# A change to a kernel

A Trainium2 kernel in raw Bass. Each change is traced through the code before it is run; then its result is given, and at the end why.

## The kernel

This version passes the check below. Parts that the changes do not touch are left out, as marked.

~~~python
from contextlib import ExitStack
import concourse.bass as bass
from concourse import mybir
F32 = mybir.dt.float32
BF16 = mybir.dt.bfloat16
I32 = mybir.dt.int32
ALU = mybir.AluOpType
ACT = mybir.ActivationFunctionType
AX = mybir.AxisListType
N, E, D = 6250, 106250, 96
DE32 = 32
COPIES = (0, 64, 96)
PART_AT = (0, 64, 96)
P = 128
QT = 4
Q = QT * P
CT = 4 * QT
CHUNK = CT * P
PAIRS = -(-E // (2 * CHUNK))
# ... lines 20 to 25 stand in the diff
NT = GT * GROUPS
# ... lines 27 to 34 stand in the diff
EPS = 1e-5
SLOPE = 0.01
PASSES = 6
EDGE32, EDGE17, PLAIN = "edge32", "edge17", "plain"
KIND = [EDGE32, EDGE32, EDGE17, PLAIN, PLAIN, PLAIN]
IS_MAX = [True, True, False, False, False, False]
HISTOGRAM = {0: "dst", 3: "src"}
def gnn_kernel(nc, x_nodes, x_t, src_t, dst_t, dst_now, dst_before, ea17_t, ea32_t, ea17_rows, ea32_rows,
               w_l0_msg1, w_l0_root1, w_l0_edge1, w_l0_msg2, w_l0_root2, w_l0_edge2,
               w_edge_in, b_edge_in, w_edge_out, w_self, w_neigh, w_l3, out):
    tables = [nc.dram_tensor(f"table{p}", [NP, D], F32).ap() for p in range(PASSES)]
    rows = nc.dram_tensor("scanned_rows", [EP + 1, D], F32).ap()
    keep_sum_d = nc.dram_tensor("keep_sum_d", [1, EP], BF16).ap()
    keep_max_d = nc.dram_tensor("keep_max_d", [1, EP], BF16).ap()
    ordered = nc.dram_tensor("ordered", [EP, ROW], F32).ap()
    ordered_ea = {EDGE32: nc.dram_tensor("ordered_ea32_t", [DE32, EP], F32).ap(),
                  EDGE17: nc.dram_tensor("ordered_ea17_t", [DE32, EP], F32).ap()}
# ... lines 52 to 58 stand in the diff
    bn_dim = nc.vector.BN_STATS_DIM
    ctx = ExitStack()
    with ctx:
        def sb(name, shape, dt=F32):
            return ctx.enter_context(nc.sbuf_tensor(name, shape, dt))
        def sem(name):
            return ctx.enter_context(nc.semaphore(name))
        src_ix = sb("src_ix", [P, 2, CT], I32)
        gath = sb("gath", [P, 2, CT, D])
        ea = sb("ea", [P, 2, CHUNK])
        parts = sb("parts", [P, 2, CHUNK], BF16)
        w_in = sb("w_in", [P, D])
        w_parts = [sb(f"w_parts{n}", [P, D], BF16) for n in range(3)]
# ... lines 72 to 78 stand in the diff
        x_sb = sb("x_sb", [P, NT, D])
        r_sb = sb("r_sb", [P, NT, D])
        agg = sb("agg", [P, 2, GT, D])
        node = sb("node", [P, 2, GT, D])
        node_t = sb("node_t", [D + 1, 2, GN])
        y = sb("y", [P, 2, GT, D])
        v = sb("v", [P, 2, GT, D])
        sq = sb("sq", [P, GT, D])
        moments = sb("moments", [P, GT, bn_dim])
        mean_var = sb("mean_var", [P, 2, GT, 2])
        rstd = sb("rstd", [P, GT])
        eps = sb("eps", [P, 1])
        dev = sb("dev", [P, 2, GT])
        end_ix = sb("end_ix", [P, 2, GT], I32)
        ends = sb("ends", [P, NT], I32)
        ids = sb("ids", [P, 2, TILES], I32)
        part = sb("part", [P, TILES], I32)
        lo = {k: sb(f"lo_{k}", [P, TILES], BF16) for k in ("dst", "src")}
        hi = {k: sb(f"hi_{k}", [P, TILES], BF16) for k in ("dst", "src")}
        flag = sb("flag", [P, TILES])
        keep_s = sb("keep_s", [P, TILES], BF16)
        keep_m = sb("keep_m", [P, TILES], BF16)
# ... lines 101 to 109 left out
        ident = sb("ident", [P, P])
        upper = sb("upper", [P, P])
        ones = sb("ones", [P, P])
        iota_i = sb("iota_i", [P, P], I32)
# ... lines 114 to 116 left out
        unordered = sb("unordered", [P, 1], I32)
        edge_row = sb("edge_row", [P, ROW])
        edge_col = sb("edge_col", [2 * DE32, P])
        dst_all = sb("dst_all", [P, P], I32)
# ... lines 121 to 129 left out
        to = sb("to", [P, 1], I32)
        minus_one = sb("minus_one", [1, 1], I32)
        W = {}
        FIRST_USED = ("msg1", "root1")
        loads = [("msg1", w_l0_msg1), ("root1", w_l0_root1), ("edge1", w_l0_edge1),
                 ("msg2", w_l0_msg2), ("root2", w_l0_root2), ("edge2", w_l0_edge2),
                 ("edge_in_b", b_edge_in), ("edge_out", w_edge_out),
                 ("self", w_self), ("neigh", w_neigh), ("l3", w_l3)]
        for name, ap in loads:
            W[name] = sb(f"w_{name}", list(ap.shape))
        banks = ctx.enter_context(nc.psum_tensor("banks", [P, 8, 512], F32))
        back_ps = [banks[:, b, 0:QT * D] for b in (0, 1)]
        w_ps = [banks[:, b, 0:QT * D] for b in (2, 3)]
        turn_ps = [banks[0:D, b, :] for b in (4, 5)]
# ... lines 144 to 147 left out
        one_lo_ps, edge_col_ps = banks[:, 2, 0:P], banks[0:2 * DE32, 2, 0:P]
        place_ps, count_ps = banks[:, 3, 0:NT], banks[:, 4, 0:NT]
        node_turn_ps = banks[0:D, 2:4, :].rearrange("p b c -> p (b c)")[:, 0:GN]
        y_ps = [banks[:, b, 0:GF] for b in (4, 5)]
        r_ps = [banks[:, b, 0:GF] for b in (6, 7)]
# ... lines 153 to 172 left out
        s_weights = sem("s_weights")
        s_more_weights = sem("s_more_weights")
        s_ids = sem("s_ids")
        s_seq = sem("s_seq")
        s_const = sem("s_const")
        s_split = sem("s_split")
# ... lines 179 to 184 stand in the diff
        s_gath = [sem(f"s_gath{k}") for k in range(8)]
        s_hid_ps = sem("s_hid_ps")
        s_hid = sem("s_hid")
        s_part = [sem(f"s_part{n}") for n in range(3)]
        s_rest = [sem(f"s_rest{n}") for n in range(2)]
        s_w_in = sem("s_w_in")
        s_w_parts = sem("s_w_parts")
        s_w = sem("s_w")
        s_msg = sem("s_msg")
        s_turn = sem("s_turn")
        s_scan = sem("s_scan")
        s_back = sem("s_back")
        s_evac = sem("s_evac")
        s_rows = [sem(f"s_rows{b}") for b in (0, 1)]
# ... lines 199 to 201 left out
        s_deg = sem("s_deg")
        s_prefix = sem("s_prefix")
        s_ends = sem("s_ends")
# ... lines 205 to 211 stand in the diff
        s_node = in_parts("s_node", 1, 2, 6)
        s_nturn = in_parts("s_nturn", 1, 2, 3, 6)
        s_nt = in_parts("s_nt", 1, 2, 3, 6)
        s_mm = in_parts("s_mm", 0, 1, 2, 3, 6)
        s_copied = in_parts("s_copied", 0, 1, 2, 3, 6)
        s_y = in_parts("s_y", 0, 1, 3, 4, 5, 6)
# ... lines 218 to 223 stand in the diff
                pair(i, False, False)
            pair(PAIRS - 1, False, True)
        def over_groups(eng, *stages):
            def step(i, b, known):
                for stage, lag in stages:
                    g = 2 * i + b - lag if known else None
                    if not known or 0 <= g < GROUPS:
                        stage(i + (b - lag) // 2, (b - lag) % 2, known and g < 2)
            for s in range(4):
                step(s // 2, s % 2, True)
            with eng.Fori(2, GPAIRS) as i:
                step(i, 0, False)
                step(i, 1, False)
            for s in range(GROUPS, GROUPS + max(lag for _, lag in stages)):
                step(s // 2, s % 2, True)
        def under(i, k, n):
            return type(i) is int and 8 * i + k < n
        def of_group(table, i, b):
            return table[:, bass.ds((2 * i + b) * GT, GT), :]
        def spread(table, i, b):
            return table[:, bass.ds((2 * i + b) * GT, GT)].unsqueeze(2).to_broadcast([P, GT, D])
# ... lines 245 to 264 stand in the diff
                with sp.Fori(0, TILES) as t:
                    sp.wait_ge(o_tile, t + 1)
                    sp.sem_inc(s_passed, 1)
                    tile = bass.ds(P * t, P)
                    sp.dma_start(edge_row[:, 0:DE32], ea32_rows[tile, :]).then_inc(o_load, 16)
                    sp.dma_start(edge_row[:, DE32:2 * DE32], ea17_rows[tile, :]).then_inc(o_load, 16)
                    sp.dma_start(dst_all[:, :], dst_seq[0:1, tile].to_broadcast([P, P])).then_inc(o_load, 16)
                sp.wait_ge(o_tile, TILES + 1)
                sp.dma_start(ordered_dst[0:1].unsqueeze(0), minus_one[:, :]).then_inc(o_out, 16)
                with sp.Fori(0, TILES) as t:
# ... lines 275 to 278 left out
                    tile = bass.ds(P * t, P)
# ... lines 280 to 282 left out
                    sp.dma_start(ordered_ea[EDGE32][:, tile], edge_col[0:DE32, :]).then_inc(o_out, 16)
                    sp.dma_start(ordered_ea[EDGE17][:, tile], edge_col[DE32:2 * DE32, :]).then_inc(o_out, 16)
                    sp.dma_start(ordered_dst[bass.ds(P * t + 1, P)].unsqueeze(1),
                                 edge_row[:, DST_AT:DST_AT + 1].bitcast(I32)).then_inc(o_out, 16)
                sp.wait_ge(o_ids, TILES + 1)
                sp.dma_start(ordered_src, ids[:, 1, :]).then_inc(o_out, 16)
                sp.wait_ge(o_out, 16 + 48 * TILES + 16)
                sp.dma_start(part[:, :], ordered_dst[1:1 + EP].rearrange("(p n) -> p n", p=P)).then_inc(s_seq, 16)
                sp.dma_start(flag[:, :].bitcast(I32), ordered_dst[0:EP].rearrange("(p n) -> p n", p=P)).then_inc(s_seq, 16)
            def load_edges(to, given, ordered_here, done):
                sp.sem_inc(s_passed, 1)
                with sp.If(out_of_order > 0):
                    sp.dma_start(to, ordered_here).then_inc(done, 16)
                with sp.Else():
                    sp.dma_start(to, given).then_inc(done, 16)
# ... lines 298 to 301 left out
            for p in range(PASSES):
                edge_src = {EDGE32: ea32_t, EDGE17: ea17_t}.get(KIND[p])
                keep_d = keep_max_d if IS_MAX[p] else keep_sum_d
# ... lines 305 to 324 stand in the diff
                        sp.dma_start(keep[:, b, :], keep_d[0:1, at].to_broadcast([D, CHUNK])).then_inc(s_keep[b], 16)
                over_pairs(sp, loads_of_pair)
                n = p + 1
                if p == 0:
                    over_groups(sp, (store_y(n, tables_v[1]), 0))
                elif p == 1:
                    def store_node(i, b, first):
                        sp.wait_ge(s_node[n], 2 * i + b + 1)
                        sp.dma_start(of_group(tables_v[2], i, b), node[:, b, :, :]).then_inc(s_table[n][b], 16)
                    over_groups(sp, (store_node, 0))
                elif p < 5:
                    def store_r(i, b, first):
                        sp.wait_ge(s_y[n], 2 * i + b + 1)
                        sp.dma_start(of_group(tables_v[p + 1], i, b), of_group(r_sb, i, b)).then_inc(s_table[n][b], 16)
                    over_groups(sp, (store_r, 0))
                else:
                    over_groups(sp, (store_y(n, out_v), 0))
            for b in (0, 1):
                sp.wait_ge(s_table[PASSES][b], 16 * GPAIRS)
        @block.gpsimd
        def _(pool):
            pool.memset(ident[:, :], 1.0)
# ... lines 347 to 349 left out
            pool.iota(iota_i[:, :], [[1, P]], base=0, channel_multiplier=0).then_inc(s_const, 1)
            pool.drain()
            pool.tensor_copy(iota_b[:, :], iota_i[:, :]).then_inc(s_const, 1)
            pool.affine_select(out=ident[:, :], in_=ident[:, :], compare_op=ALU.is_equal, fill=0.0, base=0,
                               pattern=[[-1, P]], channel_multiplier=1).then_inc(s_const, 1)
            pool.affine_select(out=upper[:, :], in_=upper[:, :], compare_op=ALU.is_ge, fill=0.0, base=0,
# ... lines 356 to 358 left out
            with pool.If(out_of_order > 0):
# ... lines 360 to 362 left out
                with pool.Fori(0, TILES) as t:
                    pool.wait_ge(o_to, t + 1)
                    pool.sem_inc(s_passed, 1)
                    pool.indirect_dma_start(ordered[:, :], bass.IndirectOffsetOnAxis(ap=to[:, 0:1], axis=0),
# ... lines 367 to 369 left out
            for p in range(PASSES):
                for b in (0, 1):
                    pool.wait_ge(s_table[p][b], 16 * GPAIRS)
                def gather_pair(i, first, last):
                    for b in (0, 1):
                        pool.wait_ge(s_ix[b], 16 * (PAIRS * p + i + 1))
                        for k in range(4):
                            if not first:
                                q = QUARTERS * p + 8 * i + 4 * b + k - 7
                                pool.wait_ge(s_turn if KIND[p] == PLAIN else s_msg, q)
                            pool.sem_inc(s_passed, 1)
                            for t in range(QT * k, QT * k + QT):
                                pool.indirect_dma_start(
                                    gath[:, b, t, :], None, tables[p][:, :],
                                    bass.IndirectOffsetOnAxis(ap=src_ix[:, b, t:t + 1], axis=0),
                                ).then_inc(s_gath[4 * b + k], 16)
# ... lines 386 to 392 stand in the diff
                    if not first:
                        pool.wait_ge({2: s_nturn, 5: s_node}.get(p, s_agg_used)[n], 2 * i + b - 1)
                    pool.tensor_copy(end_ix[:, b, :], ends[:, bass.ds((2 * i + b) * GT, GT)]).then_inc(s_end_ix[n], 1)
                    pool.wait_ge(s_end_ix[n], 2 * i + b + 1)
                    pool.sem_inc(s_passed, 1)
                    for t in range(GT):
                        pool.indirect_dma_start(
                            agg[:, b, t, :], None, rows[:, :],
                            bass.IndirectOffsetOnAxis(ap=end_ix[:, b, t:t + 1], axis=0),
                        ).then_inc(s_agg[n][b], 16)
                over_groups(pool, (gather_ends, 0))
        @block.tensor
# ... lines 405 to 434 stand in the diff
                pe.wait_ge(s_copied[0], GROUPS)
                with pe.Fori(0, QUARTERS) as q:
                    pe.wait_ge(o_hot, q + 1)
                    for t in range(QT):
                        m = pe.matmul(hist_ps, hot_lo[:, 0, t, :], hot_hi[:, 0, t, :], start=t == 0, stop=t == QT - 1)
# ... lines 440 to 443 left out
                with pe.Fori(0, TILES) as t:
                    pe.wait_ge(o_one, t + 1)
                    pe.transpose(one_lo_ps, one_lo[:, :], ident[:, :]).then_inc(o_turn, 1)
                    pe.matmul(count_ps, one_lo[:, :], one_hi[:, :], start=True, stop=True)
                    pe.wait_ge(o_turned, t + 1)
                    pe.matmul(place_ps, one_lo_t[:, :], place[:, :], start=True, stop=True).then_inc(o_found, 1)
                with pe.Fori(0, TILES) as t:
# ... lines 451 to 456 stand in the diff
                if p < 3:
                    pe.wait_ge(s_copied[p], GROUPS)
                def hidden(i, k):
                    b, at = k // 4, k % 4 * Q
                    if at == 0:
                        pe.wait_ge(s_part[2], 2 * i + b + 1)
                    if not under(i, k, 2):
                        pe.wait_ge(s_hid, 8 * i + k - 1)
                    for n in range(3):
                        m = pe.matmul(hid_ps[k % 2], w_parts[n][:, :], parts[:, b, at:at + Q],
                                      start=n == 0, stop=n == 2)
                    m.then_inc(s_hid_ps, 1)
                def edge_rows(i, k):
                    b, at = k // 4, k % 4 * Q
                    if not under(i, k, 2):
                        pe.wait_ge(s_msg, base + 8 * i + k - 1)
                    if KIND[p] == EDGE17:
                        pe.wait_ge(s_hid, 8 * i + k + 1)
                    elif at == 0:
                        pe.wait_ge(s_ea[b], 16 * (PAIRS * p + i + 1))
                    for t in range(QT):
                        if KIND[p] == EDGE17:
                            lhs, w = hid[:, k % 2, t * P:(t + 1) * P], W["edge_out"]
                        else:
                            lhs, w = ea[0:DE32, b, at + t * P:at + (t + 1) * P], W["edge1" if p == 0 else "edge2"]
                        m = pe.matmul(w_ps[k % 2][:, t * D:(t + 1) * D], lhs, w[:, :], start=True, stop=True)
                    m.then_inc(s_w, 1)
                def turn(i, k):
                    if KIND[p] == PLAIN:
                        pe.wait_ge(s_gath[k], 16 * QT * (PAIRS * p + i + 1))
                    else:
                        pe.wait_ge(s_msg, base + 8 * i + k + 1)
                    if not under(i, k, 2):
                        pe.wait_ge(s_scan, base + 8 * i + k - 1)
                    for t in range(QT):
                        if KIND[p] == PLAIN:
                            rows_in = gath[:, k // 4, QT * (k % 4) + t, :]
                        else:
                            rows_in = msg[:, k % 2, t * D:(t + 1) * D]
                        m = pe.transpose(turn_ps[k % 2][:, t * P:(t + 1) * P], rows_in, ident[:, :])
                    m.then_inc(s_turn, 1)
                def turn_back(i, k, first):
                    if first and k < LAG:
# ... lines 500 to 512 stand in the diff
                    if p not in HISTOGRAM or (first and k < 2):
                        return
                    h = k % 2
                    pe.wait_ge(s_hot, hist_base + 8 * i + k - 1)
                    for t in range(QT):
                        m = pe.matmul(hist_ps, hot_lo[:, h, t, :], hot_hi[:, h, t, :],
                                      start=first and k == 2 and t == 0, stop=last and k == 1 and t == QT - 1,
                                      skip_group_check=True)
                    m.then_inc(s_hist, 1)
                if KIND[p] == EDGE17:
# ... lines 523 to 525 left out
                if KIND[p] != PLAIN:
                    edge_rows(0, 0)
                def pair(i, first, last):
                    for k in range(8):
                        if KIND[p] == EDGE17 and not (last and k > 5):
                            hidden(i + (k + 2) // 8, (k + 2) % 8)
                        if KIND[p] != PLAIN and not (last and k == 7):
# ... lines 533 to 537 left out
                for k in range(LAG):
                    if k < 2:
                        count(PAIRS, k, False, True)
                    turn_back(PAIRS, k, False)
# ... lines 542 to 547 left out
                def turn_nodes(i, b, first):
                    if p == 2:
                        pe.wait_ge(s_agg[n][b], 16 * GT * (i + 1))
                    else:
                        pe.wait_ge(s_node[n], 2 * i + b + 1)
                    if not (first and b == 0):
                        pe.wait_ge(s_nt[n], 2 * i + b)
                    for t in range(GT):
# ... lines 556 to 589 stand in the diff
            with act.If(out_of_order > 0):
                with act.Fori(0, TILES) as t:
                    act.wait_ge(o_turn, t + 1)
                    act.activation(one_lo_t[:, :], one_lo_ps, ACT.Copy).then_inc(o_turned, 1)
                with act.Fori(0, TILES) as t:
                    act.wait_ge(o_col_ps, t + 1)
                    act.activation(edge_col[:, :], edge_col_ps, ACT.Copy).then_inc(o_col, 1)
            act.wait_ge(s_const, 5)
            act.dma_start(rows[EP:EP + 1, :], zero_row[:, :]).then_inc(s_rows[1], 16)
            for p in range(PASSES):
                base = QUARTERS * p
                def hidden_relu(i, k):
                    act.wait_ge(s_hid_ps, 8 * i + k + 1)
                    if not under(i, k, 2):
                        act.wait_ge(s_w, base + 8 * i + k - 1)
                    act.activation(hid[0:D, k % 2, :], hid_ps[k % 2], ACT.Relu, bias=W["edge_in_b"][:, 0:1])\
                       .then_inc(s_hid, 1)
                def evacuate(i, k, first):
                    if first and k < LAG:
                        return
                    g8 = (k - LAG) % 8
# ... lines 611 to 623 stand in the diff
                        act.wait_ge(s_ea[b], 16 * (2 * PAIRS + len(COPIES) * (i + 1)))
                    else:
                        act.wait_ge(s_rest[n - 1], 2 * i + b + 1)
                    if n == 0 and not (type(i) is int and i == 0):
                        act.wait_ge(s_hid_ps, 8 * i + 4 * b - 4)
                    act.activation(parts[rows_in, b, :], ea[rows_in, b, :], ACT.Copy).then_inc(s_part[n], 1)
                if KIND[p] == EDGE17:
# ... lines 631 to 636 stand in the diff
                    for k in range(8):
# ... lines 638 to 644 stand in the diff
                for k in range(LAG):
                    evacuate(PAIRS, k, False)
                n = p + 1
                if p == 0:
                    act.wait_ge(s_deg, 2)
                    act.activation(roots[:, :, :], norms[:, :, :], ACT.Sqrt).then_inc(s_roots, 1)
# ... lines 651 to 670 stand in the diff
                    act.wait_ge(s_var[n], 2 * i + b + 1)
                    act.activation(dev[:, b, :], mean_var[:, b, :, 1], ACT.Sqrt, bias=eps[:, 0:1]).then_inc(s_dev[n], 1)
                stages = {0: [(take_turned, 0), (leave, 1)],
                          1: [(deviation, 0), (take_turned, 1), (leave, 2)],
                          2: [(take_turned, 0), (deviation, 1)],
                          4: [(deviation, 0)],
                          5: [(take_turned, 0), (deviation, 1)]}.get(p)
                if stages:
                    over_groups(act, *stages)
        @block.vector
        def _(ve):
            ve.memset(eps[:, :], EPS)
            ve.memset(w_in[DE32:COPIES[1], :], 0.0)
            ve.memset(hid[D:D + 1, :, :], 1.0)
            ve.memset(node_t[D:D + 1, :, :], 1.0).then_inc(s_const, 1)
            ve.wait_ge(s_seq, 32)
            ve.tensor_tensor(keep_s[:, :], part[:, :], flag[:, :].bitcast(I32), ALU.is_lt)
            ve.drain()
# ... lines 689 to 696 stand in the diff
                ve.tensor_copy(hi[k][:, :], tile_ids)
                ve.tensor_copy(lo[k][:, :], place_ids)
                ve.drain()
            def quarter_hots(side, h, q):
                at = bass.ds(q * QT, QT)
                ve.tensor_tensor(hot_lo[:, h, :, :], lo[side][:, at].unsqueeze(2).to_broadcast([P, QT, P]),
                                 iota_b[:, :].unsqueeze(1).to_broadcast([P, QT, P]), ALU.is_equal)
                return ve.tensor_tensor(hot_hi[:, h, :, :], hi[side][:, at].unsqueeze(2).to_broadcast([P, QT, NT]),
                                        iota_b[:, 0:NT].unsqueeze(1).to_broadcast([P, QT, NT]), ALU.is_equal)
# ... lines 706 to 717 left out
            with ve.If(out_of_order > 0):
# ... lines 719 to 721 left out
                with ve.Fori(0, QUARTERS) as q:
# ... lines 723 to 731 left out
                with ve.Fori(0, TILES) as t:
                    ve.wait_ge(o_load, 48 * t + 48)
                    for n, at in ((0, DST_AT), (1, SRC_AT)):
                        ve.tensor_copy(edge_row[:, at:at + 1].bitcast(I32), ids[:, n, bass.ds(t, 1)])
                    ve.tensor_scalar(one_lo[:, :], iota_b[:, :], lo["dst"][:, bass.ds(t, 1)], None, ALU.is_equal)
                    ve.tensor_scalar(one_hi[:, :], iota_b[:, 0:NT], hi["dst"][:, bass.ds(t, 1)], None, ALU.is_equal)\
# ... lines 738 to 751 left out
                    ve.tensor_tensor(to[:, :], found[:, :], rank[:, :], ALU.add).then_inc(o_to, 1)
                ve.sem_inc(o_ids, 1)
                with ve.Fori(0, TILES) as t:
                    ve.wait_ge(o_row, 16 * t + 16)
                    ve.tensor_copy(ids[:, 0, bass.ds(t, 1)], edge_row[:, DST_AT:DST_AT + 1].bitcast(I32))
                    ve.tensor_copy(ids[:, 1, bass.ds(t, 1)], edge_row[:, SRC_AT:SRC_AT + 1].bitcast(I32)).then_inc(o_ids, 1)
# ... lines 758 to 768 left out
            ve.wait_ge(s_w_in, 16 * len(COPIES))
            for n in range(3):
                ve.drain()
                ve.tensor_copy(w_parts[n][:, :], w_in[:, :])
                ve.drain()
                if n < 2:
                    ve.tensor_tensor(w_in[:, :], w_in[:, :], w_parts[n][:, :], ALU.subtract)
            ve.memset(parts[DE32:COPIES[1], :, :], 0.0)
            ve.memset(ea[DE32:COPIES[1], :, :], 0.0).then_inc(s_w_parts, 1)
            ve.wait_ge(s_const, 5)
            ve.drain()
            for p in range(PASSES):
                base = QUARTERS * p
                keep_op, take_op = (ALU.min, ALU.max) if IS_MAX[p] else (ALU.mult, ALU.add)
                def message(i, k):
                    ve.wait_ge(s_w, base + 8 * i + k + 1)
                    ve.wait_ge(s_gath[k], 16 * QT * (PAIRS * p + i + 1))
                    if not under(i, k, 2):
                        ve.wait_ge(s_turn, base + 8 * i + k - 1)
                    ve.tensor_tensor(msg[:, k % 2, :], w_ps[k % 2],
                                     gath[:, k // 4, QT * (k % 4):QT * (k % 4) + QT, :].rearrange("p t f -> p (t f)"),
                                     ALU.add if KIND[p] == EDGE32 else ALU.mult).then_inc(s_msg, 1)
                def leave_rest(i, b, n):
                    rows_in = slice(PART_AT[n + 1], P)
                    ve.wait_ge(s_part[n], 2 * i + b + 1)
                    ve.tensor_tensor(ea[rows_in, b, :], ea[rows_in, b, :], parts[rows_in, b, :], ALU.subtract)\
                      .then_inc(s_rest[n], 1)
                def scan_quarter(i, k, first):
                    b, at = k // 4, k % 4 * Q
                    if at == 0:
                        ve.wait_ge(s_keep[b], 16 * (PAIRS * p + i + 1))
                        if not first:
                            ve.wait_ge(s_back, base + 8 * i + k - 4)
                    if first and k == 0:
# ... lines 803 to 811 stand in the diff
                    if p not in HISTOGRAM:
                        return
                    side = HISTOGRAM[p]
                    h = k % 2
                    if not (first and k < 2):
                        ve.wait_ge(s_hist, hist_base + 8 * i + k - 1)
                    quarter_hots(side, h, 8 * i + k).then_inc(s_hot, 1)
                if KIND[p] == EDGE17:
# ... lines 820 to 825 stand in the diff
                    for k in range(8):
                        if KIND[p] != PLAIN and not (last and k == 7):
# ... lines 828 to 834 stand in the diff
                over_pairs(ve, pair)
                if p == 0:
                    ve.wait_ge(s_hist, QUARTERS)
# ... lines 838 to 844 left out
                    ve.scalar_tensor_tensor(below[:, :], below[:, :], -1.0 - EP, has[:, :], ALU.add, ALU.mult)
                    ve.drain()
                    ve.tensor_scalar(ends[:, :], below[:, :], float(EP), None, ALU.add).then_inc(s_ends, 1)
# ... lines 848 to 851 left out
                elif p == 3:
                    ve.wait_ge(s_hist, 2 * QUARTERS)
# ... lines 854 to 860 left out
                if p < 3:
                    ve.wait_ge(s_copied[p], GROUPS)
                def statistics(b):
                    ve.drain()
                    for t in range(GT):
                        ve.bn_stats(moments[:, t, :], v[:, b, t, :])
                    ve.drain()
                    for t in range(GT):
                        last = ve.bn_aggr(mean_var[:, b, t, :], moments[:, t, :])
                    last.then_inc(s_var[n], 1)
                def add_and_rectify(i, b, first):
                    ve.drain()
                    ve.wait_ge(s_agg[n][b], 16 * GT * (i + 1))
                    ve.tensor_tensor(v[:, b, :, :], agg[:, b, :, :], of_group(r_sb, i, b), ALU.add)\
# ... lines 875 to 886 left out
                def dense_sum(i, b, first):
                    products_in = y_ps[b].rearrange("p (t f) -> p t f", f=D)
                    ve.drain()
                    ve.wait_ge(s_mm[n], 2 * i + b + 1)
                    if p == 2:
                        ve.tensor_tensor(v[:, b, :, :], products_in, of_group(r_sb, i, b), ALU.add)\
                          .then_inc(s_copied[n], 1)
                        ve.drain()
                        ve.scalar_tensor_tensor(v[:, b, :, :], v[:, b, :, :], 0.0, of_group(x_sb, i, b), ALU.max, ALU.add)
                    else:
                        ve.tensor_tensor(v[:, b, :, :], products_in, of_group(x_sb, i, b), ALU.add)\
                          .then_inc(s_copied[n], 1)
                    statistics(b)
                def hop(i, b, first):
                    ve.drain()
                    ve.wait_ge(s_agg[n][b], 16 * GT * (i + 1))
# ... lines 903 to 905 left out
                    if p == 3:
                        ve.tensor_tensor(of_group(r_sb, i, b), v[:, b, :, :], spread(dis2, i, b), ALU.mult)\
                          .then_inc(s_y[n], 1)
# ... lines 909 to 913 left out
                def scale_in(i, b, first):
                    ve.wait_ge(s_agg[n][b], 16 * GT * (i + 1))
# ... lines 916 to 919 left out
                def normalise(i, b, first):
# ... lines 921 to 924 left out
                    def scaled(to):
                        for t in range(GT):
                            last = ve.tensor_scalar(to(t), v[:, b, t, :], mean_var[:, b, t, 0:1], rstd[:, t:t + 1],
                                                    ALU.subtract, ALU.mult)
                        return last
                    if p == 1:
                        if not first:
                            ve.wait_ge(s_nturn[n], 2 * i + b - 1)
                            ve.wait_ge(s_copied[n], 2 * i + b - 1)
                            ve.wait_ge(s_table[n][b], 16 * i)
                        scaled(lambda t: node[:, b, t, :]).then_inc(s_node[n], 1)
                    elif p == 5:
                        if not first:
                            ve.wait_ge(s_table[n][b], 16 * i)
                        scaled(lambda t: y[:, b, t, :]).then_inc(s_y[n], 1)
                    else:
                        scaled(lambda t: x_sb[:, bass.ds((2 * i + b) * GT + t, 1), :].rearrange("p a f -> p (a f)"))
                        ve.drain()
                        ve.tensor_tensor(of_group(r_sb, i, b), of_group(x_sb, i, b),
                                         spread(dis if p == 2 else outn, i, b), ALU.mult).then_inc(s_y[n], 1)
# ... lines 945 to 962 left out
    before = np.concatenate([np.full((1,), -1, dst.dtype), dst[:-1]])
# ... lines 964 to 986 left out
~~~

## The check

Each version is built for the chip and then run in the instruction-level simulator with its race detector on. The run must end, and the outputs must be finite and agree with the reference within bounds. A version can fail by a data race, a semaphore race, a deadlock, NaN or inf, wrong values, a read of memory that it has not written, or a refusal by the build. The simulator fills memory that was never written with NaN and refuses most reads of bytes that still belong to an earlier tile.

## Change 1, to the kernel above

~~~diff
--- before.py
+++ after.py
@@ -20,6 +20,7 @@
 EP = PAIRS * 2 * CHUNK
 TILES = EP // P
 QUARTERS = 8 * PAIRS
+STORES = (PAIRS, PAIRS + 3)
 GT = 5
 GROUPS = 10
 GPAIRS = GROUPS // 2
@@ -27,8 +28,8 @@
 NP = NT * P
 GN = GT * P
 GF = GT * D
-SPLIT_AT = {3: (1, 0, 0), 4: (1, 0, 1), 5: (1, 0, 2), 7: (1, 1, 0), 0: (0, 1, 1), 1: (0, 1, 2)}
-LAG = 5
+SPLIT_AT = {2: (1, 0, 0), 3: (1, 0, 1), 4: (1, 0, 2), 6: (1, 1, 0), 7: (1, 1, 1), 0: (0, 1, 2)}
+LAG = 2
 ROW = 2 * DE32 + 2
 SRC_AT, DST_AT = 2 * DE32, 2 * DE32 + 1
 BIG = 3.3895313892515355e38
@@ -52,7 +53,7 @@
     ordered_src = nc.dram_tensor("ordered_src_t", [P, TILES], I32).ap()
     ordered_dst = nc.dram_tensor("ordered_dst", [1 + EP], I32).ap()
     dst_seq = dst_now.rearrange("p n -> (p n)").unsqueeze(0)
-    rows_v = rows[0:EP, :].rearrange("(c p j) f -> p c (j f)", p=P, j=CT)
+    rows_v = rows[0:EP, :].rearrange("(q p j) f -> p q (j f)", p=P, j=QT)
     tables_v = [t.rearrange("(t p) f -> p t f", p=P) for t in tables]
     x_v = x_nodes.rearrange("(t p) f -> p t f", p=P)
     out_v = out.rearrange("(t p) f -> p t f", p=P)
@@ -72,7 +73,7 @@
         keep = sb("keep", [D, 2, CHUNK], BF16)
         msg = sb("msg", [P, 2, QT * D])
         hid = sb("hid", [D + 1, 2, Q])
-        scan = sb("scan", [D, 2, CHUNK])
+        scan = sb("scan", [D + 1, 2, CHUNK])
         back = sb("back", [P, 2, CT * D])
         hot_lo = sb("hot_lo", [P, 2, QT, P], BF16)
         hot_hi = sb("hot_hi", [P, 2, QT, NT], BF16)
@@ -179,6 +180,8 @@
         s_keep_made = sem("s_keep_made")
         s_keep_out = sem("s_keep_out")
         s_x = sem("s_x")
+        s_ones_row = sem("s_ones_row")
+        s_x_t = [sem(f"s_x_t{n}") for n in range(GPAIRS)]
         s_ix = [sem(f"s_ix{b}") for b in (0, 1)]
         s_ea = [sem(f"s_ea{b}") for b in (0, 1)]
         s_keep = [sem(f"s_keep{b}") for b in (0, 1)]
@@ -205,7 +208,6 @@
         s_roots = sem("s_roots")
         def in_parts(name, *which):
             return {n: sem(f"{name}_{n}") for n in which}
-        s_nt_in = [sem(f"s_nt_in{b}") for b in (0, 1)]
         s_end_ix = in_parts("s_end_ix", 1, 2, 3, 4, 5, 6)
         s_agg = {n: [sem(f"s_agg{b}_{n}") for b in (0, 1)] for n in (1, 2, 3, 4, 5, 6)}
         s_agg_used = in_parts("s_agg_used", 1, 2, 4, 5)
@@ -218,6 +220,9 @@
         s_var = in_parts("s_var", 2, 3, 5, 6)
         s_dev = in_parts("s_dev", 2, 3, 5, 6)
         s_table = {n: [sem(f"s_table{b}_{n}") for b in (0, 1)] for n in range(PASSES + 1)}
+        def x_columns(g, groups=1, k=D):
+            to, at = (scan, g) if g < 6 else (back, g - 6)
+            return to[0:k, :, :].rearrange("p b e -> p (b e)")[:, at * GN:(at + groups) * GN]
         def over_pairs(eng, pair):
             pair(0, True, False)
             with eng.Fori(1, PAIRS - 1) as i:
@@ -245,20 +250,18 @@
         block = ctx.enter_context(nc.Block())
         @block.sync
         def _(sp):
-            for name, ap in loads:
-                sp.dma_start(W[name][:, :], ap).then_inc(s_weights if name in FIRST_USED else s_more_weights, 16)
-            def load_x_t(i, b, first):
-                if not first:
-                    sp.wait_ge(s_mm[0], 2 * i + b - 1)
-                sp.dma_start(node_t[0:D, b, :], x_t[:, bass.ds((2 * i + b) * GN, GN)]).then_inc(s_nt_in[b], 16)
+            sp.dma_start(W["msg1"][:, :], w_l0_msg1).then_inc(s_weights, 16)
+            for n in range(GPAIRS):
+                sp.dma_start(x_columns(2 * n, 2), x_t[:, 2 * n * GN:2 * (n + 1) * GN]).then_inc(s_x_t[n], 16)
+            sp.dma_start(W["root1"][:, :], w_l0_root1).then_inc(s_weights, 16)
             def store_y(n, table):
                 def group(i, b, first):
                     sp.wait_ge(s_y[n], 2 * i + b + 1)
                     sp.dma_start(of_group(table, i, b), y[:, b, :, :]).then_inc(s_table[n][b], 16)
                 return group
-            for to in COPIES:
-                sp.dma_start(w_in[to:to + DE32, :], w_edge_in).then_inc(s_w_in, 16)
-            over_groups(sp, (load_x_t, 0), (store_y(0, tables_v[0]), 1))
+            for g in range(GROUPS):
+                sp.wait_ge(s_y[0], g + 1)
+                sp.dma_start(of_group(tables_v[0], 0, g), of_group(x_sb, 0, g)).then_inc(s_table[0][g % 2], 16)
             sp.wait_ge(s_order, 1)
             out_of_order = sp.value_load(unordered[0:1, 0:1], min_val=0, max_val=1)
             with sp.If(out_of_order > 0):
@@ -305,20 +308,20 @@
                 def loads_of_pair(i, first, last):
                     for b in (0, 1):
                         q = 8 * i + 4 * b
+                        at = bass.ds(CHUNK * (2 * i + b), CHUNK)
+                        if edge_src is not None:
+                            if not first:
+                                if KIND[p] == EDGE17:
+                                    sp.wait_ge(s_part[2], 2 * i + b - 1)
+                                else:
+                                    sp.wait_ge(s_w, QUARTERS * p + q - 4)
+                            for to in (COPIES if KIND[p] == EDGE17 else (0,)):
+                                load_edges(ea[to:to + DE32, b, :], edge_src[:, at], ordered_ea[KIND[p]][:, at], s_ea[b])
                         if not first:
                             for k in range(4):
                                 sp.wait_ge(s_gath[4 * b + k], 16 * QT * (PAIRS * p + i))
                         tiles = bass.ds(CT * (2 * i + b), CT)
                         load_edges(src_ix[:, b, :], src_t[:, tiles], ordered_src[:, tiles], s_ix[b])
-                        at = bass.ds(CHUNK * (2 * i + b), CHUNK)
-                        if edge_src is not None:
-                            if not first:
-                                if KIND[p] == EDGE17:
-                                    sp.wait_ge(s_hid_ps, q - 4)
-                                else:
-                                    sp.wait_ge(s_w, QUARTERS * p + q - 4)
-                            for to in (COPIES if KIND[p] == EDGE17 else (0,)):
-                                load_edges(ea[to:to + DE32, b, :], edge_src[:, at], ordered_ea[KIND[p]][:, at], s_ea[b])
                         if not first:
                             sp.wait_ge(s_scan, QUARTERS * p + q - 4)
                             sp.sem_inc(s_passed, 1)
@@ -386,7 +389,7 @@
                 over_pairs(pool, gather_pair)
                 n = p + 1
                 for b in (0, 1):
-                    pool.wait_ge(s_rows[b], 16 * (PAIRS * (p + 1) + b))
+                    pool.wait_ge(s_rows[b], 16 * (STORES[b] * (p + 1) + b))
                 if p == 0:
                     pool.wait_ge(s_ends, 1)
                 def gather_ends(i, b, first):
@@ -405,30 +408,25 @@
         def _(pe):
             pe.wait_ge(s_const, 5)
             pe.wait_ge(s_weights, 16 * len(FIRST_USED))
-            def products(done, b, weights):
-                for to, w in zip((y_ps[b], r_ps[b]), weights):
-                    if w is None:
-                        continue
-                    k = W[w].shape[0]
-                    for t in range(GT):
-                        m = pe.matmul(to[:, t * D:(t + 1) * D], node_t[0:k, b, t * P:(t + 1) * P], W[w][:, :],
-                                      start=True, stop=True)
+            def products(done, to, columns, w):
+                for t in range(GT):
+                    m = pe.matmul(to[:, t * D:(t + 1) * D], columns[:, t * P:(t + 1) * P], W[w][0:columns.shape[0], :],
+                                  start=True, stop=True)
                 m.then_inc(done, 1)
-            def project_x(i, b, first):
-                pe.wait_ge(s_nt_in[b], 16 * (i + 1))
-                if not first:
-                    pe.wait_ge(s_y[0], 2 * i + b - 1)
-                products(s_mm[0], b, ("msg1", None))
-            def root_x(i, b, first):
-                pe.wait_ge(s_nt_in[b], 16 * (i + 1 + GPAIRS))
-                if not first:
-                    pe.wait_ge(s_copied[0], 2 * i + b - 1)
-                products(s_mm[0], b, (None, "root1"))
             pe.wait_ge(s_falls, 1)
             pe.matmul(falls_ps, ones[:, :], falls[:, :], start=True, stop=True).then_inc(s_falls_sum, 1)
-            over_groups(pe, (project_x, 0))
+            for g in range(GROUPS):
+                if g % 2 == 0:
+                    pe.wait_ge(s_x_t[g // 2], 16)
+                if g >= 2:
+                    pe.wait_ge(s_y[0], g - 1)
+                products(s_mm[0], y_ps[g % 2], x_columns(g), "msg1")
             pe.wait_ge(s_order, 1)
-            over_groups(pe, (root_x, 0))
+            pe.wait_ge(s_ones_row, 1)
+            for g in range(GROUPS):
+                if g >= 2:
+                    pe.wait_ge(s_copied[0], g - 1)
+                products(s_mm[0], r_ps[g % 2], x_columns(g, k=D + 1), "root1")
             out_of_order = pe.value_load(unordered[0:1, 0:1], min_val=0, max_val=1)
             with pe.If(out_of_order > 0):
                 pe.wait_ge(s_y[0], GROUPS)
@@ -451,6 +449,8 @@
                     pe.wait_ge(o_row, 16 * t + 16)
                     pe.sem_inc(s_passed, 1)
                     pe.transpose(edge_col_ps, edge_row[:, 0:2 * DE32], ident[:, :]).then_inc(o_col_ps, 1)
+            def columns_of(w, b):
+                return node_t[0:W[w].shape[0], b, :]
             pe.wait_ge(s_more_weights, 16 * (len(loads) - len(FIRST_USED)))
             for p in range(PASSES):
                 base = QUARTERS * p
@@ -500,13 +500,12 @@
                         return
                     g8 = (k - LAG) % 8
                     b, g = g8 // 4, g8 % 4
-                    if g == 0:
-                        pe.wait_ge(s_scan, base + 8 * i + k - LAG + 4)
+                    pe.wait_ge(s_scan, base + 8 * i + k - LAG + 1)
                     if not (first and k < LAG + 2):
                         pe.wait_ge(s_evac, base + 8 * i + k - LAG - 1)
                     for t in range(QT):
                         m = pe.transpose(back_ps[g8 % 2][:, t * D:(t + 1) * D],
-                                         scan[:, b, QT * g + t:CHUNK:CT], ident[0:D, 0:D])
+                                         scan[0:D, b, Q * g + t:Q * (g + 1):QT], ident[0:D, 0:D])
                     m.then_inc(s_back, 1)
                 hist_base = QUARTERS * (p // 3)
                 def count(i, k, first, last):
@@ -556,34 +555,39 @@
                         m = pe.transpose(node_turn_ps[:, t * P:(t + 1) * P],
                                          agg[:, b, t, :] if p == 2 else node[:, b, t, :], ident[:, :])
                     m.then_inc(s_nturn[n], 1)
-                weights = {0: ("msg2", "root2"), 1: (None, "self"), 2: ("neigh", None), 5: ("l3", None)}.get(p)
+                y_weight = {0: "msg2", 2: "neigh", 5: "l3"}.get(p)
+                r_weight = {0: "root2", 1: "self"}.get(p)
                 def multiply(i, b, first):
                     pe.wait_ge(s_nt[n], 2 * i + b + 1)
                     if not first:
                         pe.wait_ge(s_copied[n], 2 * i + b - 1)
-                    products(s_mm[n], b, weights)
-                if weights:
+                    if y_weight:
+                        products(s_mm[n], y_ps[b], columns_of(y_weight, b), y_weight)
+                    if r_weight:
+                        products(s_mm[n], r_ps[b], columns_of(r_weight, b), r_weight)
+                if y_weight or r_weight:
                     over_groups(pe, (turn_nodes, 0), (multiply, 1))
         @block.scalar
         def _(act):
             act.dma_start(part[:, :], dst_now).then_inc(s_seq, 16)
             act.dma_start(flag[:, :].bitcast(I32), dst_before).then_inc(s_seq, 16)
+            for g in range(GROUPS):
+                act.wait_ge(s_mm[0], g + 1)
+                act.activation(of_group(x_sb, 0, g), y_ps[g % 2].rearrange("p (t f) -> p t f", f=D), ACT.Copy)\
+                   .then_inc(s_y[0], 1)
+            for name, ap in loads:
+                if name not in FIRST_USED:
+                    act.dma_start(W[name][:, :], ap).then_inc(s_more_weights, 16)
             act.dma_start(ids[:, 0, :], dst_t).then_inc(s_ids, 16)
             act.dma_start(ids[:, 1, :], src_t).then_inc(s_ids, 16)
-            def leave_x(i, b, first):
-                if not first:
-                    act.wait_ge(s_table[0][b], 16 * i)
-                act.wait_ge(s_mm[0], 2 * i + b + 1)
-                act.activation(y[:, b, :, :], y_ps[b].rearrange("p (t f) -> p t f", f=D), ACT.Copy).then_inc(s_y[0], 1)
-            def load_x_t_again(i, b, first):
-                act.wait_ge(s_mm[0], GROUPS + 2 * i + b - 1)
-                act.dma_start(node_t[0:D, b, :], x_t[:, bass.ds((2 * i + b) * GN, GN)]).then_inc(s_nt_in[b], 16)
-            def leave_root(i, b, first):
-                act.wait_ge(s_mm[0], GROUPS + 2 * i + b + 1)
-                act.activation(of_group(r_sb, i, b), r_ps[b].rearrange("p (t f) -> p t f", f=D), ACT.Copy)\
+            for to in COPIES:
+                act.dma_start(w_in[to:to + DE32, :], w_edge_in).then_inc(s_w_in, 16)
+            for g in range(GROUPS):
+                act.wait_ge(s_mm[0], GROUPS + g + 1)
+                act.activation(of_group(r_sb, 0, g), r_ps[g % 2].rearrange("p (t f) -> p t f", f=D), ACT.Copy)\
                    .then_inc(s_copied[0], 1)
-            over_groups(act, (leave_x, 0))
-            over_groups(act, (load_x_t_again, 0), (leave_root, 1))
+            for b in (0, 1):
+                act.wait_ge(s_table[0][b], 16 * GPAIRS)
             act.dma_start(x_sb[:, :, :], x_v).then_inc(s_x, 16)
             act.wait_ge(s_order, 1)
             out_of_order = act.value_load(unordered[0:1, 0:1], min_val=0, max_val=1)
@@ -611,13 +615,16 @@
                     b, g = g8 // 4, g8 % 4
                     turn_i = i if k >= LAG else i - 1
                     if g == 0 and not (p == 0 and first):
-                        act.wait_ge(s_rows[b], 16 * (PAIRS * p + turn_i + b))
+                        act.wait_ge(s_rows[b], 16 * (STORES[b] * p + turn_i + b))
                     act.wait_ge(s_back, base + 8 * i + k - LAG + 1)
                     act.activation(back[:, b, g * QT * D:(g + 1) * QT * D], back_ps[g8 % 2], ACT.Copy).then_inc(s_evac, 1)
-                    if g == 3:
+                    last_chunk = type(turn_i) is int and 2 * turn_i + b == 2 * PAIRS - 1
+                    if g == 3 or last_chunk:
+                        n = 1 if last_chunk else 4
                         act.wait_ge(s_evac, base + 8 * i + k - LAG + 1)
-                        act.dma_start(rows_v[:, bass.ds(2 * turn_i + b, 1), :].rearrange("p c x -> p (c x)"),
-                                      back[:, b, :]).then_inc(s_rows[b], 16)
+                        act.dma_start(rows_v[:, bass.ds(8 * turn_i + g8 - n + 1, n), :],
+                                      back[:, b, (g - n + 1) * QT * D:(g + 1) * QT * D]
+                                      .rearrange("p (q x) -> p q x", q=n)).then_inc(s_rows[b], 16)
                 def take_part(i, b, n):
                     rows_in = slice(PART_AT[n], P)
                     if n == 0:
@@ -631,6 +638,7 @@
                     for n in range(3):
                         take_part(0, 0, n)
                     take_part(0, 1, 0)
+                    take_part(0, 1, 1)
                     hidden_relu(0, 0)
                     hidden_relu(0, 1)
                 def pair(i, first, last):
@@ -638,7 +646,7 @@
                         if KIND[p] == EDGE17 and not (last and k > 5):
                             hidden_relu(i + (k + 2) // 8, (k + 2) % 8)
                         evacuate(i, k, first)
-                        if KIND[p] == EDGE17 and k in SPLIT_AT and not (last and k > 1):
+                        if KIND[p] == EDGE17 and k in SPLIT_AT and not (last and k > 0):
                             turn, b, n = SPLIT_AT[k]
                             take_part(i + turn, b, n)
                 over_pairs(act, pair)
@@ -651,20 +659,22 @@
                 if p == 3:
                     act.wait_ge(s_deg, 3)
                     act.activation(roots[:, 0, :], outn[:, :], ACT.Sqrt).then_inc(s_roots, 1)
+                each = 2 if p == 0 else 1
                 def take_turned(i, b, first):
                     act.wait_ge(s_nturn[n], 2 * i + b + 1)
                     if not first:
-                        act.wait_ge(s_mm[n], 2 * i + b - 1)
+                        act.wait_ge(s_mm[n], each * (2 * i + b - 1))
                     act.activation(node_t[0:D, b, :], node_turn_ps, ACT.Copy).then_inc(s_nt[n], 1)
                 def leave(i, b, first):
                     if p == 1:
                         act.activation(of_group(x_sb, i, b), node[:, b, :, :], ACT.Copy)
-                    act.wait_ge(s_mm[n], 2 * i + b + 1)
                     if p == 0:
+                        act.wait_ge(s_mm[n], 2 * (2 * i + b) + 1)
                         if not first:
                             act.wait_ge(s_table[n][b], 16 * i)
                         act.activation(y[:, b, :, :], y_ps[b].rearrange("p (t f) -> p t f", f=D), ACT.Copy)\
                            .then_inc(s_y[n], 1)
+                    act.wait_ge(s_mm[n], each * (2 * i + b + 1))
                     act.activation(of_group(r_sb, i, b), r_ps[b].rearrange("p (t f) -> p t f", f=D), ACT.Copy)\
                        .then_inc(s_copied[n], 1)
                 def deviation(i, b, first):
@@ -689,8 +699,11 @@
             ve.tensor_reduce(falls[:, :], keep_s[:, :], AX.X, ALU.max).then_inc(s_falls, 1)
             ve.wait_ge(s_falls_sum, 1)
             ve.tensor_scalar(unordered[:, :], falls_ps, 0.5, None, ALU.is_gt).then_inc(s_order, 1)
+            ve.memset(scan[D:D + 1, :, :], 1.0)
+            ve.memset(back[D:D + 1, :, :], 1.0).then_inc(s_ones_row, 1)
             def split_ids(n, k):
-                tile_ids, place_ids = (back[:, b, 0:TILES].bitcast(I32) for b in (0, 1))
+                tile_ids, place_ids = (x[:, :, :, :].rearrange("p b t f -> p (b t f)")[:, 0:TILES].bitcast(I32)
+                                       for x in (v, node))
                 ve.tensor_scalar(tile_ids, ids[:, n, :], 7, None, ALU.arith_shift_right)
                 ve.tensor_scalar(place_ids, ids[:, n, :], P - 1, None, ALU.bitwise_and)
                 ve.drain()
@@ -803,9 +816,9 @@
                         start = 0.0
                     else:
                         ve.wait_ge(s_scan, base + 8 * i + k)
-                        start = scan[:, b, at - 1:at] if at else scan[:, 1 - b, CHUNK - 1:CHUNK]
+                        start = scan[0:D, b, at - 1:at] if at else scan[0:D, 1 - b, CHUNK - 1:CHUNK]
                     ve.wait_ge(s_turn, base + 8 * i + k + 1)
-                    ve.tensor_tensor_scan(scan[:, b, at:at + Q], keep[:, b, at:at + Q], turn_ps[k % 2],
+                    ve.tensor_tensor_scan(scan[0:D, b, at:at + Q], keep[:, b, at:at + Q], turn_ps[k % 2],
                                           start, keep_op, take_op).then_inc(s_scan, 1)
                 hist_base = QUARTERS * (p // 3)
                 def one_hots(i, k, first):
@@ -820,6 +833,7 @@
                     leave_rest(0, 0, 0)
                     leave_rest(0, 0, 1)
                     leave_rest(0, 1, 0)
+                    leave_rest(0, 1, 1)
                 if KIND[p] != PLAIN:
                     message(0, 0)
                 def pair(i, first, last):
@@ -828,7 +842,7 @@
                             message(i + (k + 1) // 8, (k + 1) % 8)
                         scan_quarter(i, k, first)
                         one_hots(i, k, first)
-                        if KIND[p] == EDGE17 and k in SPLIT_AT and not (last and k > 1):
+                        if KIND[p] == EDGE17 and k in SPLIT_AT and not (last and k > 0):
                             turn, b, n = SPLIT_AT[k]
                             if n < 2:
                                 leave_rest(i + turn, b, n)
~~~

### Trace

1. The hunks in order.
 - `STORES = (26, 29)`, `SPLIT_AT`, and `LAG` 5→2.
 - `rows_v` is cut by quarters, and `scan` gains partition 96.
 - `s_ones_row` and five `s_x_t` are added; `s_nt_in` is removed; `x_columns` lays x_t in `scan` and `back`.
 - SP: x loads; table 0 stored from `x_sb`; `ea` loads moved before `src_ix` and gated on `s_part[2]`.
 - Pool: new `s_rows` totals.
 - PE: `products`, prologue, per-quarter `turn_back`, `multiply`.
 - ACT: prologue, `evacuate`, splits, `take_turned`, `leave`.
 - VE: ones rows, `split_ids` scratch in `v`/`node`, scan slices, splits.

2. Sizes. CHUNK = 2048, PAIRS = ceil(106250/4096) = 26, EP = 106496, TILES = 832, QUARTERS = 208, GN = 640. `scan` has 4096 columns; g = 5 ends at 3840. `back` has 3072; g = 9 ends at 2560. The paired load of g = 4 covers 2560..3840 and g = 6 starts `back` at 0, so no pair straddles. All are in bounds. `scan` grows in partitions only, so it costs no bytes per partition.

3. Does root1 read an unwritten row? `x_columns(g, k=D + 1)` reads partition 96. VE memsets `scan[D:D + 1]`, then `back[D:D + 1]` with the increment on the second; VE is strict FIFO. PE has `pe.wait_ge(s_ones_row, 1)` first, and waited `s_x_t[g // 2]` for every pair in the msg1 loop. DMAs write 0:96 and memsets only 96, so they are disjoint; start partition 96 is a quadrant boundary. The shapes of the weight arrays are not printed; msg1 takes 96 rows and root1 97.

4. PSUM in the prologue. msg1 for g = 2 waits `s_y[0]` ≥ 1, that is, ACT has copied g = 0 out of bank 4; g = 9 waits 8, covering g = 7. Root uses banks 6 and 7 under `s_copied[0]` ≥ g-1. `s_mm[0]` goes 1..10 then 11..20, which match ACT's `g + 1` and `GROUPS + g + 1`. The banks are therefore handed over one group at a time.

5. Can the prologue deadlock? ACT issues `part` and `flag` first, so VE gets `s_seq` 32 and raises `s_falls`; PE raises `s_falls_sum`; VE raises `s_order` and `s_ones_row` before it needs `s_ids`. ACT issues ids and `w_in` after its ten copies, which need only msg1. `s_weights` gets 32 from SP with no wait ahead of it. `s_more_weights` gets nine loads. There is no cycle.

6. `x_sb` as staging. SP waits `s_y[0]` ≥ g+1 and adds 16 to `s_table[0][g % 2]`: five each, 80 = 16*GPAIRS. The Trainium skill warns that DMAs sharing a semaphore make intermediate values meaningless; here Pool and ACT wait only for 80, the full total. ACT reloads `x_sb` after both waits, so the stores have finished reading.

7. When are the x columns overwritten? ACT writes `back` in pass 0 after having waited `s_mm[0]` ≥ 20. VE writes `scan` after `s_turn`, whose PE instruction follows `pe.wait_ge(s_copied[0], GROUPS)`, itself after 20 products. Both orders are closed.

8. `split_ids` scratch: `v` and `node` each hold 2*5*96 = 960 ≥ 832 words. Moving off `back` is needed because x is there. Printed users of `v` and `node` start in the node phases. Lines 706-717 are left out.

9. `rows_v`: row = 512q + 4p + j. PE takes columns `Q*g + t : Q*(g+1) : QT`, 128 of them, column p being 4p+t, into block t on partition p. Block t of quarter g sits at `(4g+t)*96` in `back`. A four-quarter store goes to 8i+g8-3..8i+g8. Row equals edge position, as the end indices need.

10. `s_rows` counts. b=0: 26 stores per pass. b=1: 25 whole stores plus four single quarters = 29, plus the zero row once. The last chunk is turn_i = 25, b=1: g8 = 4, 5 at k = 6, 7 of the last pair, g8 = 6, 7 at `evacuate(PAIRS, 0..1)`, turn_i = 25, an int each time. Quarters 204..207 are stored. In the Fori, turn_i is symbolic and stays below 25. The first refill at p=1, b=1 waits 16*(29+0+1), all earlier stores; Pool waits 16*(29(p+1)+1). Every wait equals the complete total issued, so a partial sum cannot satisfy it.

11. `turn_back`: quarter 8i+k-2 waits `s_scan` ≥ base+8i+k-1, exactly its own scan. Bank reuse waits `s_evac` ≥ 8i+k-3, two quarters earlier. VE's reuse of a scan half waits `s_back` ≥ 8i+k-4, which counts quarters through 8i+k-5, the old chunk's last; PE issues that at step 8i+k-3, before VE needs it. `count` at step k needs quarter k-2's hots. The tail runs k = 0, 1 and both the final `count`s happen.

12. Splits in pass 2. Prologue: chunk (0,0) all three parts; (0,1) parts 0 and 1, with matching VE `leave_rest`. Step 0 takes (0,1,2). Hidden(i,4) is issued at PE step 2 and needs `s_part[2]` ≥ 2i+2, raised at ACT step 0; hidden(i+1,0) at step 6 needs 2i+3, raised at step 4. Part (i+1,0,0) at step 2 waits `s_hid_ps` ≥ 8i+4, met by hidden(i,3) at PE step 1; (i+1,1,0) at step 6 waits 8i+8, hidden(i,7) at step 5. ACT step 3 waits VE's step 2 residual, and step 0 waits VE's step 7. Those VE steps need PE work of the same steps, none waiting on the later ACT step. At the last pair only k=0 remains. No loop forms.

13. Is `ea` freed too soon? The last reader of a chunk is part 2, which follows both subtractions. Chunk 2i+b waits `s_part[2]` ≥ 2i+b-1, counting chunk 2i+b-2. Hidden reads `parts`, not `ea`. SP reaches `ea[0]` of pair i after waiting `s_scan` 8(i-1), and ACT wants it at step 2 of pair i-1; `ea[1]` comes after scan (i-1,3), wanted at step 6. Liveness holds. `at` is defined before both uses. EDGE32 keeps its `s_w` wait.

14. Node phase of pass 0: two products per group. y waits 2g+1, r waits 2(g+1), and `node_t` reuse waits 2(g-1), both products of g-2. `s_copied` follows the y copy on ACT, so PE may rewrite both banks. Pass 1 has one increment, `each = 1`; passes 2 and 5 likewise match VE's `2 * i + b + 1`.

15. No fault was found. The riskiest new access is the PE read of x in `scan`/`back` with the row at 96, closed by `pe.wait_ge(s_ones_row, 1)`; next is the split last store, closed by the full totals in `STORES`. The remaining doubt is in lines left out. The forecast is a pass.

Verdict before the run: it passes the check (chance of passing: 86 in 100).

### Result

The version passed the check.

## Why change 1 passed

A near version failed with a semaphore race:

~~~text
SemaphoreRace: Activation (I-7961) waits for semaphore $230 s_table0_0 >= 16, which can be met by SP (I-60) (incremented it to 16) and also by SP (I-76) (incremented it to 80): on hardware the wait may pass after either.
~~~

From that version to this one:

~~~diff
--- before.py
+++ after.py
@@ -262,5 +262,5 @@
             for g in range(GROUPS):
                 sp.wait_ge(s_y[0], g + 1)
-                sp.dma_start(of_group(tables_v[0], 0, g), of_group(r_sb, 0, g)).then_inc(s_table[0][g % 2], 16)
+                sp.dma_start(of_group(tables_v[0], 0, g), of_group(x_sb, 0, g)).then_inc(s_table[0][g % 2], 16)
             sp.wait_ge(s_order, 1)
             out_of_order = sp.value_load(unordered[0:1, 0:1], min_val=0, max_val=1)
@@ -574,5 +574,5 @@
             for g in range(GROUPS):
                 act.wait_ge(s_mm[0], g + 1)
-                act.activation(of_group(r_sb, 0, g), y_ps[g % 2].rearrange("p (t f) -> p t f", f=D), ACT.Copy)\
+                act.activation(of_group(x_sb, 0, g), y_ps[g % 2].rearrange("p (t f) -> p t f", f=D), ACT.Copy)\
                    .then_inc(s_y[0], 1)
             for name, ap in loads:
@@ -584,8 +584,9 @@
                 act.dma_start(w_in[to:to + DE32, :], w_edge_in).then_inc(s_w_in, 16)
             for g in range(GROUPS):
-                act.wait_ge(s_table[0][g % 2], 16 * (g // 2 + 1))
                 act.wait_ge(s_mm[0], GROUPS + g + 1)
                 act.activation(of_group(r_sb, 0, g), r_ps[g % 2].rearrange("p (t f) -> p t f", f=D), ACT.Copy)\
                    .then_inc(s_copied[0], 1)
+            for b in (0, 1):
+                act.wait_ge(s_table[0][b], 16 * GPAIRS)
             act.dma_start(x_sb[:, :, :], x_v).then_inc(s_x, 16)
             act.wait_ge(s_order, 1)
~~~

The version holds because message products for table 0 are staged in `x_sb`, which is not overwritten until every store has landed. ACT copies each group into `of_group(x_sb, 0, g)`, and SP stores it after `sp.wait_ge(s_y[0], g + 1)`. SP waits for no earlier store, so up to five stores per parity add 16 each to one `s_table[0][g % 2]`. The printed consumers wait only for the total: `act.wait_ge(s_table[0][b], 16 * GPAIRS)` gives 80 before `x_sb` is reloaded, and Pool waits for the same 80 before gathering.

The near version staged in `r_sb`, which the root copies then overwrite group by group. For that it waited with `act.wait_ge(s_table[0][g % 2], 16 * (g // 2 + 1))` before each root copy. Its first value is the message's `s_table0_0 >= 16`, which SP's increment to 16 or its later one to 80 can meet. With `x_sb` as staging the root copies write `r_sb` freely, so no partial count is needed.

The rule is the message's. The Trainium skill's DMA page gives the ground for it: engines finish independently, so with several DMAs in flight on one semaphore a partial count does not show which has landed. The near version's harm on a chip was not run.

The trace in hindsight. The forecast was right. Step 6 decided it: five stores per semaphore, "80 = 16*GPAIRS", and consumers that wait only for the full total. The near version's message confirms that an intermediate wait on this semaphore is refused where a later store is ordered neither after the wait nor after the stores it counts. Step 15 named the row at partition 96 and the split last store as the riskiest places instead. Recounting `STORES` gives 26 for b = 0, and 25 + 4 = 29 plus the zero row for b = 1, so step 10 stands. Step 5's "need only msg1" is too narrow: before these products PE also waits for root1 through `s_weights` 32, and for `s_falls` and `s_x_t`. None of these waits on ACT's later loads, so its conclusion holds. Step 3's 97 rows for root1 rested on weight shapes that are not printed, and step 8 left lines unseen. The pass settles both for the simulator, along with step 12's absence of a loop.

To carry over. When several DMAs in flight share one semaphore, check that every consumer waits for the full total, or that each increment it does not count is ordered after its wait or after the increments it counts. If a buffer must be reused group by group, check whether its reuse forces a wait on a partial count.
